# Causal masking of the transposed attention scores: moved from PSUM mask matmuls to a GpSimd select on the exponentiated tile, with the GpSimd stream reordered around it

A Trainium2 kernel in raw Bass, reviewed for correctness before it was run.

## The reference

~~~python
import numpy as np
import jax
import jax.numpy as jnp
def _softmax(x, axis=-1):
    return jax.nn.softmax(x, axis=axis)
def _gelu(x):
    return jax.nn.gelu(x, approximate=True)
def _silu(x):
    return jax.nn.silu(x)
def _sigmoid(x):
    return jax.nn.sigmoid(x)
def _layernorm(x, axis=-1, eps=1e-05):
    m = jnp.mean(x, axis=axis, keepdims=True)
    v = jnp.var(x, axis=axis, keepdims=True)
    return (x - m) / jnp.sqrt(v + eps)
def _scatter_add(tgt, idx, src, axis=0):
    return tgt.at[idx].add(src)
def _segment_sum(src, seg, n):
    return jax.ops.segment_sum(src, seg, n)
kernel_name = 'mk_hybrid_d1_jaxref_r8_493cba'
def setup_inputs(seed: int=0):
    np.random.seed(seed)
    _w = jnp.asarray
    def _L0_attn_a_setup():
        import jax, jax.numpy as jnp
        import numpy as np
        import math
        HIDDEN = 512
        NUM_HEADS = 32
        HEAD_DIM = HIDDEN // NUM_HEADS
        SCALE = 1.0 / HEAD_DIM
        def _alibi_slopes(n_heads: int) -> np.ndarray:
            cp2 = 2 ** math.floor(math.log2(n_heads))
            base = 2 ** (-2 ** (-(math.log2(cp2) - 3)))
            slopes = base ** np.arange(1, cp2 + 1, dtype=np.float32)
            if cp2 != n_heads:
                extra_base = 2 ** (-2 ** (-(math.log2(2 * cp2) - 3)))
                n_rem = min(cp2, n_heads - cp2)
                extra = extra_base ** np.arange(1, 1 + 2 * n_rem, 2, dtype=np.float32)
                slopes = np.concatenate([slopes, extra])
            return slopes.astype(np.float32)
        key = jax.random.key(seed)
        k1, k2, k3, k4, k5 = jax.random.split(key, 5)
        B, S = (2, 256)
        return {'hidden_states': jax.random.normal(k1, (B, S, HIDDEN), dtype=jnp.float32), 'w_attn': jax.random.normal(k2, (HIDDEN, 3 * HIDDEN), dtype=jnp.float32) * 0.02, 'b_attn': jnp.zeros((3 * HIDDEN,), dtype=jnp.float32), 'w_proj': jax.random.normal(k3, (HIDDEN, HIDDEN), dtype=jnp.float32) * 0.02, 'b_proj': jnp.zeros((HIDDEN,), dtype=jnp.float32)}
    _L0_attn_a_in = _L0_attn_a_setup()
    def _L0_attn_b_setup():
        import jax, jax.numpy as jnp
        import numpy as np
        K_FACTOR = 0.5
        key = jax.random.key(seed)
        k1, k2, k3, k4 = jax.random.split(key, 4)
        B, S, H, I = (1, 256, 512, 1376)
        x = jax.random.normal(k1, (B, S, H), dtype=jnp.float32)
        w_gate = jax.random.normal(k2, (I, H), dtype=jnp.float32) * 0.02
        w_up = jax.random.normal(k3, (I, H), dtype=jnp.float32) * 0.02
        w_down = jax.random.normal(k4, (H, I), dtype=jnp.float32) * 0.02
        return {'x': x, 'w_gate': w_gate, 'w_up': w_up, 'w_down': w_down}
    _L0_attn_b_in = _L0_attn_b_setup()
    def _L0_ffn_setup():
        import jax, jax.numpy as jnp
        import numpy as np
        B, S, D = (4, 256, 512)
        NUM_EXPERTS, TOP_K = (3, 2)
        def _expert_outputs(h, w1, b1, w2, b2):
            pre = jnp.einsum('bsd,edf->ebsf', h, w1) + b1[:, None, None, :]
            act = jnp.stack([jnp.tanh(pre[0]), jax.nn.gelu(pre[1], approximate=False), jax.nn.silu(pre[2])])
            return jnp.einsum('ebsf,efd->ebsd', act, w2) + b2[:, None, None, :]
        key = jax.random.key(seed)
        ks = jax.random.split(key, 8)
        scale_in = 1.0 / np.sqrt(D)
        scale_gate = 1.0 / np.sqrt(D + 1)
        return {'h': jax.random.normal(ks[0], (B, S, D), dtype=jnp.float32), 'gate_w': jax.random.uniform(ks[1], (D + 1, NUM_EXPERTS), minval=-scale_gate, maxval=scale_gate, dtype=jnp.float32), 'gate_b': jnp.zeros((NUM_EXPERTS,), dtype=jnp.float32), 'w1': jax.random.uniform(ks[2], (NUM_EXPERTS, D, D), minval=-scale_in, maxval=scale_in, dtype=jnp.float32), 'b1': jnp.zeros((NUM_EXPERTS, D), dtype=jnp.float32), 'w2': jax.random.uniform(ks[3], (NUM_EXPERTS, D, D), minval=-scale_in, maxval=scale_in, dtype=jnp.float32), 'b2': jnp.zeros((NUM_EXPERTS, D), dtype=jnp.float32)}
    _L0_ffn_in = _L0_ffn_setup()
    _d = {'L0_attn_a_hidden_states': _L0_attn_a_in['hidden_states'], 'L0_attn_a_w_attn': _L0_attn_a_in['w_attn'], 'L0_attn_a_b_attn': _L0_attn_a_in['b_attn'], 'L0_attn_a_w_proj': _L0_attn_a_in['w_proj'], 'L0_attn_a_b_proj': _L0_attn_a_in['b_proj'], 'L0_attn_b_w_gate': _L0_attn_b_in['w_gate'], 'L0_attn_b_w_up': _L0_attn_b_in['w_up'], 'L0_attn_b_w_down': _L0_attn_b_in['w_down'], 'L0_ffn_gate_w': _L0_ffn_in['gate_w'], 'L0_ffn_gate_b': _L0_ffn_in['gate_b'], 'L0_ffn_w1': _L0_ffn_in['w1'], 'L0_ffn_b1': _L0_ffn_in['b1'], 'L0_ffn_w2': _L0_ffn_in['w2'], 'L0_ffn_b2': _L0_ffn_in['b2']}
    _x0 = _d['L0_attn_a_hidden_states']
    _d['L0_attn_a_hidden_states'] = jax.random.normal(jax.random.fold_in(jax.random.key(seed), 1), (4, 256, 512), dtype=_x0.dtype)
    del _x0
    return _d
def reference(L0_attn_a_hidden_states, L0_attn_a_w_attn, L0_attn_a_b_attn, L0_attn_a_w_proj, L0_attn_a_b_proj, L0_attn_b_w_gate, L0_attn_b_w_up, L0_attn_b_w_down, L0_ffn_gate_w, L0_ffn_gate_b, L0_ffn_w1, L0_ffn_b1, L0_ffn_w2, L0_ffn_b2):
    def _L0_attn_a_ref(hidden_states, w_attn, b_attn, w_proj, b_proj):
        import jax, jax.numpy as jnp
        import numpy as np
        import math
        HIDDEN = 512
        NUM_HEADS = 32
        HEAD_DIM = HIDDEN // NUM_HEADS
        SCALE = 1.0 / HEAD_DIM
        def _alibi_slopes(n_heads: int) -> np.ndarray:
            cp2 = 2 ** math.floor(math.log2(n_heads))
            base = 2 ** (-2 ** (-(math.log2(cp2) - 3)))
            slopes = base ** np.arange(1, cp2 + 1, dtype=np.float32)
            if cp2 != n_heads:
                extra_base = 2 ** (-2 ** (-(math.log2(2 * cp2) - 3)))
                n_rem = min(cp2, n_heads - cp2)
                extra = extra_base ** np.arange(1, 1 + 2 * n_rem, 2, dtype=np.float32)
                slopes = np.concatenate([slopes, extra])
            return slopes.astype(np.float32)
        B, S, _ = hidden_states.shape
        H, D = (NUM_HEADS, HEAD_DIM)
        qkv = hidden_states @ w_attn + b_attn
        q, k, v = jnp.split(qkv, 3, axis=-1)
        q = q.reshape(B, S, H, D)
        k = k.reshape(B, S, H, D)
        v = v.reshape(B, S, H, D)
        scores = jnp.einsum('bqhd,bkhd->bhqk', q, k) * SCALE
        slopes = jnp.asarray(_alibi_slopes(H))
        pos = jnp.arange(S)
        rel = pos[None, :] - pos[:, None]
        bias = slopes[:, None, None] * rel[None, :, :]
        causal = rel <= 0
        scores = jnp.where(causal[None, None], scores + bias[None], -jnp.inf)
        attn = jax.nn.softmax(scores, axis=-1)
        out = jnp.einsum('bhqk,bkhd->bqhd', attn, v).reshape(B, S, HIDDEN)
        return out @ w_proj + b_proj
    def _L0_attn_b_ref(x, w_gate, w_up, w_down):
        import jax, jax.numpy as jnp
        import numpy as np
        K_FACTOR = 0.5
        s = jax.nn.silu(jnp.einsum('bsh,ih->bsi', x, w_gate))
        B, S, I = s.shape
        k = int(K_FACTOR * I)
        _, idx = jax.lax.top_k(-jnp.abs(s), k)
        flat = s.reshape(B * S, I)
        rows = jnp.arange(B * S)[:, None]
        flat = flat.at[rows, idx.reshape(B * S, k)].set(0.0)
        s = flat.reshape(B, S, I)
        s = s * jnp.einsum('bsh,ih->bsi', x, w_up)
        return jnp.einsum('bsi,hi->bsh', s, w_down)
    def _L0_ffn_ref(h, gate_w, gate_b, w1, b1, w2, b2):
        import jax, jax.numpy as jnp
        import numpy as np
        B, S, D = (4, 256, 512)
        NUM_EXPERTS, TOP_K = (3, 2)
        def _expert_outputs(h, w1, b1, w2, b2):
            pre = jnp.einsum('bsd,edf->ebsf', h, w1) + b1[:, None, None, :]
            act = jnp.stack([jnp.tanh(pre[0]), jax.nn.gelu(pre[1], approximate=False), jax.nn.silu(pre[2])])
            return jnp.einsum('ebsf,efd->ebsd', act, w2) + b2[:, None, None, :]
        b, s, d = h.shape
        vision_len = int(s * 0.3)
        text_strength = jnp.mean(jnp.abs(h[:, vision_len:, :]), axis=(1, 2), keepdims=True)
        vision_strength = jnp.mean(jnp.abs(h[:, :vision_len, :]), axis=(1, 2), keepdims=True)
        modality_ratio = text_strength / (vision_strength + 1e-08)
        modality_ratio = jnp.broadcast_to(modality_ratio, (b, s, 1))
        router_input = jnp.concatenate([h, modality_ratio], axis=-1)
        gate_logits = router_input @ gate_w + gate_b
        gate_scores = jax.nn.softmax(gate_logits, axis=-1)
        top_val, top_idx = jax.lax.top_k(gate_scores, TOP_K)
        top_val = top_val / (jnp.sum(top_val, axis=-1, keepdims=True) + 1e-08)
        expert_out = _expert_outputs(h, w1, b1, w2, b2)
        moe_out = jnp.zeros_like(h)
        batch_idx = jnp.arange(b)
        for i in range(TOP_K):
            j = top_idx[:, 0, i]
            out_i = expert_out[j, batch_idx]
            moe_out = moe_out + top_val[..., i:i + 1] * out_i
        return moe_out
    x = L0_attn_a_hidden_states
    x = x + _L0_attn_a_ref(_layernorm(x, axis=-1), L0_attn_a_w_attn, L0_attn_a_b_attn, L0_attn_a_w_proj, L0_attn_a_b_proj)
    x = x + _L0_ffn_ref(_layernorm(x, axis=-1), L0_ffn_gate_w, L0_ffn_gate_b, L0_ffn_w1, L0_ffn_b1, L0_ffn_w2, L0_ffn_b2)
    x = x + _L0_attn_b_ref(_layernorm(x, axis=-1), L0_attn_b_w_gate, L0_attn_b_w_up, L0_attn_b_w_down)
    x = x + _L0_ffn_ref(_layernorm(x, axis=-1), L0_ffn_gate_w, L0_ffn_gate_b, L0_ffn_w1, L0_ffn_b1, L0_ffn_w2, L0_ffn_b2)
    return x
_drawn_inputs = setup_inputs
def setup_inputs(seed=0):
    import zlib
    import numpy as np
    out = dict(_drawn_inputs(seed))
    spreads = {'L0_attn_a_b_attn': (0.0, 0.1),
     'L0_attn_a_b_proj': (0.0, 0.1),
     'L0_ffn_gate_b': (0.0, 0.1),
     'L0_ffn_b1': (0.0, 0.1),
     'L0_ffn_b2': (0.0, 0.1)}
    factors = {}
    for name, (base, spread) in spreads.items():
        noise = np.random.default_rng([zlib.crc32(name.encode()), seed]).standard_normal(out[name].shape)
        drawn = base * np.exp(spread * noise) if base else spread * noise
        out[name] = jnp.asarray(drawn.astype(out[name].dtype))
    for name, factor in factors.items():
        out[name] = (out[name] * factor).astype(out[name].dtype)
    return out
~~~

## The kernel before

This version passed the check below.

Parts that the change does not touch are left out, as marked.

~~~python
from contextlib import ExitStack
from typing import NamedTuple
import numpy as np
import concourse.bass as bass
from concourse import mybir
F32 = mybir.dt.float32
F32R = mybir.dt.float32r
BF16 = mybir.dt.bfloat16
U16 = mybir.dt.uint16
I32 = mybir.dt.int32
ALU = mybir.AluOpType
ACT = mybir.ActivationFunctionType
AX = mybir.AxisListType
P = 128
NEG = -1.0e30
EPS = 1e-5
TERMS = [(0, 0), (0, 1), (1, 0), (1, 1), (0, 2), (2, 0)]
BIAS_PARTS = 4
MAX_PARTS = 3
FIRST_GUESS = 0.78
STEPS = (0.0011, 0.0011, 0.0010, 0.0008, 0.0006)
LADDER = 8
class Signal:
    def __init__(self, sem, per, base=0):
        self.sem, self.per, self.base = sem, per, base
    def count(self, step, k):
# ... lines 27 to 109 left out
def build(nc, x_in, w_attn, b_attn, w_proj, b_proj, w_gate, w_up, w_down,
          gate_w, gate_b, w1_in, b1_in, w2_in, b2_in, k_alibi, q_alibi, out):
    B, S, D = x_in.shape
    H = k_alibi.shape[1]
    HD = D // H
    KC = D // P
    T = B * S // P
    TB = S // P
    E = w1_in.shape[0]
    I = w_gate.shape[1]
    IC = (I + P - 1) // P
    IM = I // D * D
    IT = I - IM
    G = 4
    NG = H // G
    HT = D // P
    TROWS = len(TERMS) * HD
    SROWS = TROWS + 2 * BIAS_PARTS
    MROWS = SROWS + MAX_PARTS
    SCALE = 1.0 / HD
    KEEP = I - I // 2
    BITS = 31
    AIM = KEEP - LADDER // 2
    VISION = int(S * 0.3)
    GROUPS = ((0, B - 2), (B - 2, B))
    assert TB == 2 and D == 512 and B >= 4
    with ExitStack() as ctx:
        def sem(name):
            return ctx.enter_context(nc.semaphore(name))
        def sig(name, per):
            return Signal(sem(name), per)
        SIZE = {F32: 4, F32R: 4, I32: 4, BF16: 2, U16: 2}
# ... lines 142 to 201 left out
        W = 4 * KC * D * E
        LATE = 2 * W
        FFN_AT = LATE + W
        FFN_SIZE = 41344
        G_AT = FFN_AT + FFN_SIZE
        H_AT = G_AT + W
# ... lines 208 to 214 left out
        actT = sb("actT", [P, KC, S], F32)
        qst = sb("qst", [P, H, S], BF16)
        kst = sb("kst", [P, H, S], BF16)
        v_stage = sb("v_stage", [P, TB, D], F32)
        v_ones = sb("v_ones", [P, TB, H, 2 * HD], F32)
        probs_at = at[0]
        probsT = sb("probsT", [P, 2, 3 * D], F32)
        outT = sb("outT", [P, 2, S], F32)
        o_tok = sb("o_tok", [P, TB, D], F32)
        rden = sb("rden", [P, 2, TB * G], F32)
        maskS = sb("maskS", [P, P], BF16)
        maskT = sb("maskT", [P, P], BF16)
        nmax = sb("nmax", [P, TB, H], F32)
        nmax_r = sb("nmax_r", [P, TB, H], F32)
# ... lines 229 to 231 left out
        NB_ATT = 4 * D
        bias_att = sb("bias_att", [P, NB_ATT], BF16)
        B_ATTN, B_PROJ = 0, 3 * D
# ... lines 235 to 239 left out
        NBIAS = NB_ATT + E * D
# ... lines 241 to 269 left out
        MAIN, TAIL = 4 * KC * IM, 4 * KC * IT
# ... lines 271 to 279 left out
        wdT = sb("wdT", [P, IC, D], F32, arena + LATE)
        assert MAIN + TAIL <= W and 4 * IC * D <= W
        at[0] = arena + H_AT + MAIN
        mlp_s_next = sb("mlp_s_next", [P, I], F32)
# ... lines 284 to 290 left out
        def size_rows(n):
            return (mlp_s_main, mlp_size_main) if n % 2 == 1 else (mlp_s_next, mlp_size_next)
        def turned(n):
            if n % 3 == 2:
                return hT_hi_third[:, :, :], hT_lo_third[:, :, :], hT_all_third[:, :, :]
            return hT_hi[:, n % 3], hT_lo[:, n % 3], hT_all[:, n % 3]
        ps = ctx.enter_context(nc.psum_tensor("ps", [P, 8, 512], F32))
        x_first, x_rest = sem("x_first"), sem("x_rest")
        wqkv_in = [sem(f"wqkv_in{c}") for c in range(KC)]
        wproj_in, alibi_in, bias_in = sem("wproj_in"), sem("alibi_in"), sem("bias_in")
        consts, ident_ok, bits_set = sem("consts"), sem("ident_ok"), sem("bits_set")
        ranks_set, gate_ok = sem("ranks_set"), sem("gate_ok")
        bias_cut, bias_zero, bias_in2 = sem("bias_cut"), sem("bias_zero"), sem("bias_in2")
        stat = sig("stat", 2 * TB)
        rstd_ok = sig("rstd_ok", 2)
        h_ok = sig("h_ok", TB)
        hT_ps = sig("hT_ps", TB)
        hT_ok = sig("hT_ok", TB)
        qkv_ps = sig("qkv_ps", 3 * TB)
        qv_out = sig("qv_out", 2 * TB)
        k_out = sig("k_out", TB)
        tr_ps = sig("tr_ps", 4)
        part1 = sig("part1", 4)
        res1 = sig("res1", 4)
        part2 = sig("part2", 4)
        part3 = sig("part3", 4)
        cuts_out = [sig(f"cuts_out{half}", 16 * 2) for half in range(2)]
        scat = [sig(f"scat{half}", 16 * 2 * len(TERMS)) for half in range(2)]
        GHALF = NG // 2
        v_copy = sig("v_copy", 1)
        s_ps = sig("s_ps", NG)
        max_ok = sig("max_ok", 2 * NG)
        nm_cut = sig("nm_cut", 4)
        nmT_ps = sig("nmT_ps", 1)
        nmT_ok = sig("nmT_ok", 1)
        nm_in = sig("nm_in", 16 * MAX_PARTS)
        sT_ps = sig("sT_ps", NG)
        exp_ok = sig("exp_ok", NG)
        pv_ps = sig("pv_ps", NG)
        outT_ok = sig("outT_ok", NG)
        oTr_ps = sig("oTr_ps", NG)
        rden_ok = sig("rden_ok", NG)
        norm_ok = sig("norm_ok", NG)
        oT_ps = sig("oT_ps", TB)
        oT_ok = sig("oT_ok", TB)
        y_ps = sig("y_ps", TB)
        x_add = sig("x_add", TB)
        norm2 = NormSignals(stat=sig("norm_stat", 2), rstd=sig("norm_rstd", 3))
        norm3, norm4 = norm2.later(T), norm2.later(2 * T)
        rows1 = RowSignals(logit=sig("route_logit", E), mag=sig("route_mag", 1))
        group = GroupSignals(scaled=sig("route_scaled", 2), sums=sig("route_sums", 1), taken=sig("route_taken", 1),
                             shifted=sig("route_shifted", 1), exp=sig("route_exp", 1), rank=sig("route_rank", 1),
                             coef=sig("route_coef", 1))
        route_chain = sem("route_chain")
        route1 = Route(*rows1, [group, group.later(1)])
        route2 = Route(*rows1.later(T), [group.later(2), group.later(3)])
        ffn1 = FFNSignals(row=sig("ffn_row", 1), hT_ps=sig("ffn_hT_ps", 1), hT=sig("ffn_hT", 1),
                          hT_low=sig("ffn_hT_low", 1), pre=sig("ffn_pre", 2), fun=sig("ffn_fun", 4),
                          mix=sig("ffn_mix", 5), aT_ps=sig("ffn_aT_ps", 2), aT=sig("ffn_aT", 2),
                          aT_low=sig("ffn_aT_low", 2), y_ps=sig("ffn_y_ps", 1), y_add=sig("ffn_y_add", 1),
                          b2_add=sig("ffn_b2_add", E))
        ffn2 = ffn1.later(T)
        SLOW = 1 + 4 * BITS + 8
        mlp = MLPSignals(row=sig("mlp_row", 1), hT_ps=sig("mlp_hT_ps", 1), hT=sig("mlp_hT", 2),
                         hT_low=sig("mlp_hT_low", 1), gate=sig("mlp_gate", 1), up=sig("mlp_up", 1),
                         silu=sig("mlp_silu", 1), size=sig("mlp_size", 1), probe=sig("mlp_probe", 2 + 3 * len(STEPS)),
                         pick=sig("mlp_pick", 7), check=sig("mlp_check", 1), prod=sig("mlp_prod", 3),
                         slow=sig("mlp_slow", SLOW), prodT_ps=sig("mlp_prodT_ps", 3), prodT=sig("mlp_prodT", 4),
                         y_ps=sig("mlp_y_ps", 1), y_add=sig("mlp_y_add", 1))
# ... lines 360 to 365 left out
        cuts = nc.dram_tensor("cuts", (2, 2, 3, D // 2, S), BF16, kind="Internal").ap()
# ... lines 367 to 371 left out
        HT_BANK, Y_BANK, AT_BANK = 6, 7, (4, 5)
        FIRST_HT_BANK = 5
        PROD_BANK = (6, 7, 6)
        CHECK_BANK = 7
# ... lines 376 to 380 left out
        def send_maxima(eng, b):
            need(eng, nmT_ok, b, 1)
            for m in range(MAX_PARTS):
                eng.dma_start(qst[SROWS + m:SROWS + m + 1, :, :],
                              nmaxT[m * H:(m + 1) * H, :]).then_inc(nm_in.sem, 16)
        block = ctx.enter_context(nc.Block())
        @block.sync
        def _(sp):
# ... lines 389 to 396 left out
            sp.dma_start(x_sb[:, TB:T, :], x_v[:, TB:T, :]).then_inc(x_rest, 16)
            sp.dma_start(kst[TROWS:MROWS, :, :].bitcast(U16), k_alibi).then_inc(alibi_in, 16)
            sp.dma_start(qst[TROWS:SROWS, :, :].bitcast(U16), q_alibi).then_inc(alibi_in, 16)
            sp.dma_start(gate_row[:, :], gate_w.rearrange("d e -> (d e)").partition_broadcast(P)).then_inc(gate_in, 16)
            sp.dma_start(gate_bias[:, :], gate_b.partition_broadcast(P)).then_inc(gate_in, 16)
# ... lines 402 to 404 left out
            def gather(b):
                for half in range(2):
# ... lines 407 to 413 left out
                    hs = slice(half * H // 2, (half + 1) * H // 2)
                    for side, stack in enumerate((qst, kst)):
                        for t, term in enumerate(TERMS):
                            sp.dma_start(
# ... lines 418 to 453 left out
        def _(pool):
            nc.gpsimd.memset(ident[:, :], 0.0).then_inc(ident_ok, 1)
            nc.gpsimd.memset(neg_half[:, :], -0.5).then_inc(ident_ok, 1)
            pool.wait_ge(ident_ok, 2)
            nc.gpsimd.affine_select(out=ident[:, :], in_=ident[:, :], compare_op=ALU.not_equal, fill=1.0,
                                    base=0, pattern=[[-1, P]], channel_multiplier=1).then_inc(ident_ok, 1)
            nc.gpsimd.memset(ones16[:, :], 1.0).then_inc(ident_ok, 1)
            def constants():
                nc.gpsimd.memset(maskS[:, :], 0.0).then_inc(consts, 1)
                nc.gpsimd.memset(maskT[:, :], 0.0).then_inc(consts, 1)
                nc.gpsimd.memset(vision[:, :], 1.0).then_inc(consts, 1)
                nc.gpsimd.memset(ones32[:, :], 1.0).then_inc(consts, 1)
# ... lines 466 to 469 left out
                nc.gpsimd.memset(v_ones[:, :, :, HD:2 * HD], 1.0).then_inc(consts, 1)
                pool.wait_ge(ident_ok, 3)
                nc.gpsimd.tensor_copy(ident16[:, :], ident[:, :]).then_inc(consts, 1)
                pool.wait_ge(consts, 5)
                nc.gpsimd.affine_select(out=maskS[:, :], in_=maskS[:, :], compare_op=ALU.is_ge, fill=NEG,
                                        base=0, pattern=[[-1, P]], channel_multiplier=1).then_inc(consts, 1)
                nc.gpsimd.affine_select(out=maskT[:, :], in_=maskT[:, :], compare_op=ALU.is_ge, fill=NEG,
                                        base=0, pattern=[[1, P]], channel_multiplier=-1).then_inc(consts, 1)
                nc.gpsimd.affine_select(out=vision[:, :], in_=vision[:, :], compare_op=ALU.is_ge, fill=0.0,
                                        base=VISION - 1, pattern=[[0, P]], channel_multiplier=-1).then_inc(consts, 1)
                nc.gpsimd.affine_select(out=first_row[:, :], in_=first_row[:, :], compare_op=ALU.is_ge, fill=0.0,
                                        base=0, pattern=[[0, P]], channel_multiplier=-1).then_inc(consts, 1)
                pool.wait_ge(consts, 10)
                nc.gpsimd.tensor_tensor(text[:, :], ones32[:, :], vision[:, :], ALU.subtract).then_inc(consts, 1)
                for i in range(1 + LADDER):
                    nc.gpsimd.memset(numbers[:, i:i + 1], float(i)).then_inc(bits_set, 1)
                for i in range(BITS):
                    nc.gpsimd.memset(bits[:, i:i + 1], 1 << (BITS - 1 - i)).then_inc(bits_set, 1)
            def ln(b):
                need(pool, stat, b, 2 * TB)
                nc.gpsimd.tensor_scalar(spread[:, :], moments[:, :, 1], EPS, None, ALU.add).then_inc(rstd_ok.sem, 1)
                need(pool, rstd_ok, b, 1)
                nc.gpsimd.tensor_tensor(rstd[:, :], spread[:, :], neg_half[:, :], ALU.pow).then_inc(rstd_ok.sem, 1)
            def cut(b):
                for f in range(4):
                    side, pair = f % 2, f // 2
                    need(pool, part2, b, f + 1)
                    r = resid[:, f % 2, :].rearrange("p (h t) -> p h t", h=2)
                    nc.gpsimd.tensor_tensor(parts[:, side, pair, 2, :, :], r,
                                            parts[:, side, pair, 1, :, :], ALU.subtract
                                            ).then_inc(part3.sem, 1)
            def values(b):
                need(pool, qv_out, b, 2 * TB)
                need(pool, pv_ps, b - 1, NG)
                nc.gpsimd.tensor_copy(v_ones[:, :, :, 0:HD],
                                      v_stage[:, :, :].rearrange("p j (h d) -> p j h d", d=HD)).then_inc(v_copy.sem, 1)
            def norm_rstd(norm, t):
                need(pool, norm.stat, t, 2)
                need(pool, norm.rstd, t - 1, 3)
                nc.gpsimd.tensor_scalar(ln_spread[:, :], ln_moments[:, t, 1:2], EPS, None,
                                        ALU.add).then_inc(norm.rstd.sem, 1)
                need(pool, norm.rstd, t, 1)
                nc.gpsimd.tensor_tensor(ln_rstd[:, t:t + 1], ln_spread[:, :], neg_half[:, 0:1],
                                        ALU.pow).then_inc(norm.rstd.sem, 1)
                need(pool, norm.rstd, t, 2)
                nc.gpsimd.tensor_scalar(ln_shift[:, t:t + 1], ln_moments[:, t, 0:1], -1.0, ln_rstd[:, t:t + 1],
                                        ALU.mult, ALU.mult).then_inc(norm.rstd.sem, 1)
            def scale_route(norm, route, k):
                first, last = GROUPS[k]
                ts = slice(first * TB, last * TB)
                need(pool, norm.rstd, last * TB - 1, 3)
                need(pool, route.mag, last * TB - 1, 1)
                nc.gpsimd.tensor_tensor(abs_n[:, ts], abs_sum[:, ts], ln_rstd[:, ts],
                                        ALU.mult).then_inc(route.groups[k].scaled.sem, 1)
                need(pool, route.logit, last * TB - 1, E)
                nc.gpsimd.tensor_tensor(logits_n[:, ts, :], logits[:, ts, :],
                                        ln_rstd[:, ts].unsqueeze(2).broadcast_to([P, (last - first) * TB, E]),
                                        ALU.mult).then_inc(route.groups[k].scaled.sem, 1)
            def weight_low(weight, w_high, w_low, use, e):
                need(pool, w_high, use, e + 1)
                raw, low, high = weight
                nc.gpsimd.tensor_tensor(low[:, e], raw[:, e], high[:, e].bitcast(F32),
                                        ALU.subtract).then_inc(w_low.sem, 1)
            ln(0)
            constants()
            cut(0)
            values(0)
            ln(1)
            cut(1)
            values(1)
            for b in range(B - 2):
                ln(b + 2)
                cut(b + 2)
                for j in range(TB):
                    norm_rstd(norm2, b * TB + j)
                values(b + 2)
            scale_route(norm2, route1, 0)
            for t in range((B - 2) * TB, T):
                norm_rstd(norm2, t)
            scale_route(norm2, route1, 1)
            def mlp_low(n):
                need(pool, mlp.hT, n, 2)
                high, low, whole = turned(n)
                nc.gpsimd.tensor_tensor(low, whole, high.bitcast(F32), ALU.subtract).then_inc(mlp.hT_low.sem, 1)
            for n in range(T - 2):
                norm_rstd(norm3, n)
            mlp_low(0)
            norm_rstd(norm3, T - 2)
            mlp_low(1)
            mlp_low(2)
            norm_rstd(norm3, T - 1)
            for n in range(T):
                if n >= 1:
                    norm_rstd(norm4, n - 1)
                if n + 3 < T:
                    mlp_low(n + 3)
                if n == T - 3:
                    scale_route(norm4, route2, 0)
                elif n == T - 2:
                    weight_low(w1_second, w1_high, w1_low, 1, 0)
            norm_rstd(norm4, T - 1)
            scale_route(norm4, route2, 1)
        @block.scalar
        def _(act):
            act.wait_ge(bias_zero, 1)
            for i in range(3):
                row = b_raw[32 * i:32 * i + 1]
                act.dma_start(row[:, B_PROJ:B_PROJ + D], b_proj.rearrange("(a n) -> a n", a=1)).then_inc(bias_in2, 16)
                act.dma_start(row[:, NB_ATT:NB_ATT + E * D], b1_in.rearrange("(a e) n -> a (e n)", a=1)
                              ).then_inc(bias_in2, 16)
            def project(b):
# ... lines 581 to 584 left out
                for j in range(TB):
                    need(act, qkv_ps, b, 3 * j + 1)
                    nc.scalar.mul(qk_tok[:, j, 0:D], work[j % 2], SCALE).then_inc(qv_out.sem, 1)
                    if j < TB - 1:
                        values(b, j)
            def values(b, j):
                need(act, qkv_ps, b, 3 * j + 3)
                nc.scalar.copy(v_stage[:, j, :], work[j % 2]).then_inc(qv_out.sem, 1)
            def maxima(b):
                need(act, nmT_ps, b, 1)
                nc.scalar.copy(nmaxT[0:MAX_PARTS * H, :],
                               work[0].bitcast(BF16)[0:MAX_PARTS * H, 0:S]).then_inc(nmT_ok.sem, 1)
            def cut(b, fs):
                for f in fs:
                    side, pair = f % 2, f // 2
# ... lines 600 to 611 left out
            def attend(b):
                for g in range(NG):
                    need(act, sT_ps, b, g + 1)
                    if g >= 2:
                        need(act, pv_ps, b, g - 1)
                    nc.scalar.activation(probsT[:, g % 2, :].rearrange("p (k n) -> p k n", k=3), slot[g % 2],
                                         ACT.Exp).then_inc(exp_ok.sem, 1)
                    if b == B - 1 and g == 3:
                        route_exp(route1.groups[0], *GROUPS[0])
                    if b >= 1 and g == 5:
                        magnitudes(norm2, route1, (b - 1) * TB)
                if b == B - 1:
                    for n in range(2):
                        normal_row(norm2, n, ffn1.row)
                    ffn_turned(ffn1, 0, FIRST_HT_BANK)
                if b >= 1:
                    magnitudes(norm2, route1, (b - 1) * TB + 1)
                for j in range(TB):
                    need(act, oT_ps, b, j + 1)
# ... lines 631 to 649 left out
            def functions(ffn, n, s):
# ... lines 651 to 653 left out
                if s == 0:
                    nc.scalar.activation(funs[:, 0, 0, :], x, ACT.Tanh).then_inc(ffn.fun.sem, 1)
                    nc.scalar.activation(funs[:, 0, 1, :], x, ACT.Gelu).then_inc(ffn.fun.sem, 1)
                else:
                    nc.scalar.activation(funs[:, 1, 0, :], x, ACT.Gelu).then_inc(ffn.fun.sem, 1)
                    nc.scalar.activation(funs[:, 1, 1, :], x, ACT.Tanh, scale=0.5).then_inc(ffn.fun.sem, 1)
# ... lines 660 to 663 left out
            project(0)
            values(0, TB - 1)
            cut(0, range(4))
            for b in range(B - 1):
                project(b + 1)
                cut(b + 1, (0,))
                values(b + 1, TB - 1)
                maxima(b)
                cut(b + 1, (1, 2, 3))
                attend(b)
            need(act, qkv_ps, B - 1, 3 * TB)
# ... lines 675 to 782 left out
        def _(dve):
            def ln(b):
                for j in range(TB):
                    nc.vector.bn_stats(stats[:, j, :], x_sb[:, b * TB + j, :]).then_inc(stat.sem, 1)
# ... lines 787 to 806 left out
            def maxima(b, between):
                for g in range(NG):
                    need(dve, s_ps, b, g + 1)
                    sl = slot[g % 2]
                    nc.vector.tensor_reduce(nmax[:, 0, g * G:(g + 1) * G],
                                            sl[:, 0, :].rearrange("p (h k) -> p h k", h=G),
                                            AX.X, ALU.max, negate=True).then_inc(max_ok.sem, 1)
                    nc.vector.tensor_reduce(nmax[:, 1, g * G:(g + 1) * G],
                                            sl[:, 1:3, :].rearrange("p s (h k) -> p (s h) k", h=2),
                                            AX.X, ALU.max, negate=True).then_inc(max_ok.sem, 1)
                    between(g)
                need(dve, max_ok, b, 2 * NG)
# ... lines 819 to 1130 left out
            def search_bits(n):
# ... lines 1132 to 1134 left out
                with dve.Fori(0, BITS) as bit:
# ... lines 1136 to 1141 left out
                    nc.vector.tensor_scalar(mlp_flag[:, :], size[:, :], cut_try[:, :].bitcast(F32), None,
                                            ALU.is_ge, ALU.add, accum_out=cut_count[:, :]).then_inc(mlp.slow.sem, 1)
                    after(2)
                    nc.vector.scalar_tensor_tensor(out=cut_add[:, :], in0=cut_count[:, :], scalar=float(KEEP),
# ... lines 1146 to 1160 left out
                link(nc.vector.tensor_scalar(surplus[:, :], cut_count[:, :], -float(KEEP), None, ALU.add))
                link(nc.vector.tensor_scalar(mlp_flag[:, :], size[:, :], cut, None, ALU.is_equal))
                link(nc.vector.tensor_tensor_scan(mlp_prod[:, :], mlp_flag[:, :], mlp_flag[:, :], 0.0,
                                                  ALU.add, ALU.bypass))
                link(nc.vector.scalar_tensor_tensor(out=mlp_flag[:, :], in0=mlp_prod[:, :], scalar=surplus[:, :],
                                                    in1=mlp_flag[:, :], op0=ALU.is_le, op1=ALU.mult))
                link(nc.vector.scalar_tensor_tensor(out=mlp_flag[:, :], in0=size[:, :], scalar=cut,
                                                    in1=mlp_flag[:, :], op0=ALU.is_ge, op1=ALU.subtract))
                link(nc.vector.tensor_tensor(mlp_prod[:, :], rows[:, :], up_ps, ALU.mult))
                link(nc.vector.tensor_tensor(mlp_prod[:, :], mlp_prod[:, :], mlp_flag[:, :], ALU.mult))
# ... lines 1171 to 1177 left out
            def keep_product(n):
                for k in range(3):
                    need(dve, mlp.prodT_ps, n, k + 1)
                    chunks = min(4, IC - 4 * k)
                    if k == 2 and I % P:
                        chunks -= 1
                    nc.vector.tensor_copy(prodT[:, 4 * k:4 * k + chunks, :],
# ... lines 1185 to 1197 left out
            for n in range(T):
                if n >= 1:
                    mlp_add(n - 1)
                if n == T - 1:
                    ffn_low(ffn2, 0, HT_BANK)
                product(n, router.take_sums if n == T - 3 else None)
                keep_product(n)
                if n + 1 < T:
# ... lines 1206 to 1218 left out
        def _(pe):
            def turn_rows(b):
                need(pe, h_ok, b, TB)
                for j in range(TB):
# ... lines 1223 to 1226 left out
                    m.then_inc(hT_ps.sem, 1)
            def project_part(b, j, n, first=False):
                out_ps = work[(3 * j + n) % 2]
                if j == 0 and n == 0:
                    need(pe, hT_ok, b, 1)
                elif j == 0 and n == 1:
                    need(pe, hT_ok, b, 2)
                elif (j, n) in ((0, 2), (1, 1), (1, 2)):
                    need(pe, qv_out, b, {(0, 2): 1, (1, 1): 2, (1, 2): 3}[(j, n)])
                else:
                    need(pe, k_out, b, 1)
                for c in range(KC):
                    if first:
                        pe.wait_ge(wqkv_in[c], 16)
                    nc.tensor.matmul(out_ps, actT[:, c, j * P:(j + 1) * P], wqkv[:, c, n * D:(n + 1) * D],
                                     start=(c == 0), stop=False)
                if first:
                    pe.wait_ge(bias_cut, 6)
                nc.tensor.matmul(out_ps, ones16[0:65, :], bias_att[0:65, B_ATTN + n * D:B_ATTN + (n + 1) * D],
                                 start=False, stop=True).then_inc(qkv_ps.sem, 1)
            def turn(b, fs):
                for f in fs:
# ... lines 1249 to 1254 left out
                    elif f == 2:
                        need(pe, res1, b, 1)
                        need(pe, nmT_ok, b - 1, 1)
                    else:
                        need(pe, res1, b, f - 1)
                    for i in range(2):
# ... lines 1261 to 1265 left out
                    m.then_inc(tr_ps.sem, 1)
            def diagonal(mask, n):
                return mask[:, :].unsqueeze(1).broadcast_to([P, n, P])
            def scores(b, between):
                for g in range(NG):
                    if g % GHALF == 0:
                        need(pe, scat[g // GHALF], b, scat[g // GHALF].per)
                    sl = slot[g % 2]
                    if g >= 2:
                        need(pe, max_ok, b, 2 * (g - 1))
                    nc.tensor.matmul(sl[:, 0, :].rearrange("p (h k) -> p h k", h=G), ident16[:, :], diagonal(maskS, G),
                                     start=True, stop=False, skip_group_check=True)
                    for s in range(2):
                        nc.tensor.matmul(sl[:, 1 + s, :].rearrange("p (h k) -> p h k", h=2)[:, :, P:S], ident16[:, :],
                                         diagonal(maskS, 2), start=True, stop=False, skip_group_check=True)
                    for i in range(G):
                        h = g * G + i
                        nc.tensor.matmul(sl[:, 0, i * P:(i + 1) * P], qst[0:SROWS, h, 0:P],
                                         kst[0:SROWS, h, 0:P], start=False, stop=True, skip_group_check=True)
                        m = nc.tensor.matmul(sl[:, 1 + i // 2, (i % 2) * S:(i % 2 + 1) * S],
                                             qst[0:SROWS, h, P:S], kst[0:SROWS, h, :],
                                             start=False, stop=True, skip_group_check=True)
                    m.then_inc(s_ps.sem, 1)
                    between(g)
            def maxima(b):
                need(pe, nm_cut, b, 4)
                for j in range(TB):
                    m = nc.tensor.transpose(work[0].bitcast(BF16)[0:MAX_PARTS * H, j * P:(j + 1) * P],
                                            nmax_p[:, j, :, :].rearrange("p m h -> p (m h)"), ident16[:, :])
                m.then_inc(nmT_ps.sem, 1)
            def scores_t(b, g):
                sl = slot[g % 2]
                if g >= 2:
                    need(pe, exp_ok, b, g - 1)
                nc.tensor.matmul(sl[:, 0, :].rearrange("p (h k) -> p h k", h=G), ident16[:, :], diagonal(maskT, G),
                                 start=True, stop=False, skip_group_check=True)
                for s in range(2):
                    nc.tensor.matmul(sl[:, 1 + s, :].rearrange("p (h k) -> p h k", h=2)[:, :, 0:P], ident16[:, :],
                                     diagonal(maskT, 2), start=True, stop=False, skip_group_check=True)
                for i in range(G):
                    h = g * G + i
                    nc.tensor.matmul(sl[:, 0, i * P:(i + 1) * P], kst[0:MROWS, h, P:S],
                                     qst[0:MROWS, h, P:S], start=False, stop=True, skip_group_check=True)
                    m = nc.tensor.matmul(sl[:, 1 + i // 2, (i % 2) * S:(i % 2 + 1) * S],
                                         kst[0:MROWS, h, 0:P], qst[0:MROWS, h, :],
                                         start=False, stop=True, skip_group_check=True)
                m.then_inc(sT_ps.sem, 1)
            def weigh(b, g):
                need(pe, exp_ok, b, g + 1)
                o_ps = work[g % 2]
                for i in range(G):
                    h = g * G + i
                    nc.tensor.matmul(o_ps[32 * i:32 * i + 2 * HD, 0:S], v_ones[:, 0, h, :],
                                     probsT[:, g % 2, D + i * S:D + (i + 1) * S],
                                     start=True, stop=False, tile_position=(0, 32 * i), skip_group_check=True)
                for i in range(G):
                    h = g * G + i
                    m = nc.tensor.matmul(o_ps[32 * i:32 * i + 2 * HD, P:S], v_ones[:, 1, h, :],
                                         probsT[:, g % 2, i * P:(i + 1) * P],
                                         start=False, stop=True, tile_position=(0, 32 * i), skip_group_check=True)
                m.then_inc(pv_ps.sem, 1)
            def back(b, g):
                need(pe, outT_ok, b, g + 1)
                for j in range(TB):
                    m = nc.tensor.transpose(work[g % 2][:, S + j * P:S + (j + 1) * P],
                                            outT[:, g % 2, j * P:(j + 1) * P], ident[:, :])
                m.then_inc(oTr_ps.sem, 1)
            def route_sums(route, k, bank, column):
                first_b, last_b = GROUPS[k]
                nb = last_b - first_b
                need(pe, route.groups[k].scaled, 0, 2)
                first = abs_n[:, first_b * TB:last_b * TB:2]
                second = abs_n[:, first_b * TB + 1:last_b * TB:2]
                part = ps[:, bank, column:column + (2 + E) * nb]
                nc.tensor.matmul(part[:, 0:nb], vision[:, :], first, start=True, stop=True, skip_group_check=True)
                nc.tensor.matmul(part[:, nb:2 * nb], text[:, :], first, start=True, stop=False,
                                 skip_group_check=True)
                nc.tensor.matmul(part[:, nb:2 * nb], ones32[:, :], second, start=False, stop=True,
                                 skip_group_check=True)
                nc.tensor.matmul(part[:, 2 * nb:], first_row[:, :], logits_n[:, first_b * TB:last_b * TB:2, :],
                                 start=True, stop=True, skip_group_check=True
                                 ).then_inc(route.groups[k].sums.sem, 1)
            chosen = {}
# ... lines 1349 to 1354 left out
            def ffn_front(ffn, route, w1, use, n):
# ... lines 1356 to 1365 left out
                for s in range(2):
                    e = chosen[b][s]
                    products = [(ffn.hT, hT_hi, high), (ffn.hT, hT_hi, low), (ffn.hT_low, hT_lo, high)]
                    for k, (signal, a, part) in enumerate(products):
                        need(pe, signal, n, 1)
                        for c in range(KC):
                            nc.tensor.matmul(ps[:, 2 * i + s, :], a[:, i, c, :], part[:, e, c, :],
                                             start=(k == 0 and c == 0), stop=False)
                    nc.tensor.matmul(ps[:, 2 * i + s, :], ones16[0:65, :], bias1[0:65, e, :],
                                     start=False, stop=True).then_inc(ffn.pre.sem, 1)
            def ffn_back_turn(ffn, m):
                for s in range(2):
# ... lines 1378 to 1382 left out
            def ffn_back(ffn, w2, use, m):
# ... lines 1384 to 1392 left out
                for k, (s, signal, a, part) in enumerate(products):
                    need(pe, signal, m, s + 1)
                    for c in range(KC):
                        last = nc.tensor.matmul(ps[:, Y_BANK, :], a[:, s, c, :], part[:, e[s], c, :],
                                                start=(k == 0 and c == 0),
                                                stop=(k == len(products) - 1 and c == KC - 1))
                last.then_inc(ffn.y_ps.sem, 1)
            def ffn_pe(ffn, route, w1, w2, use, bank_free, ending):
# ... lines 1401 to 1416 left out
            def attend(b):
                need(pe, nm_in, b, nm_in.per)
                need(pe, v_copy, b, 1)
                for g in range(NG + 2):
                    if g < NG:
                        scores_t(b, g)
                    if 1 <= g <= NG:
                        n = g - 1
                        if n >= 2:
                            need(pe, norm_ok, b, n - 1)
                        elif b == B - 1:
                            need(pe, x_add, b - 1, TB)
                        else:
                            need(pe, res1, b + 1, 4)
                        weigh(b, n)
                    if g >= 2:
                        back(b, g - 2)
                    if g == NG and b == B - 1:
                        ffn_turn(ffn1, 0, FIRST_HT_BANK)
                need(pe, norm_ok, b, NG)
                for j in range(TB):
                    for c in range(KC):
# ... lines 1439 to 1441 left out
                if b == B - 1:
                    ffn_front(ffn1, route1, w1_first, 0, 0)
                for j in range(TB):
                    need(pe, oT_ok, b, j + 1)
                    for c in range(KC):
                        nc.tensor.matmul(work[j], actT[:, c, j * P:(j + 1) * P], wproj[:, c, :],
                                         start=(c == 0), stop=False)
                    nc.tensor.matmul(work[j], ones16[0:65, :], bias_att[0:65, B_PROJ:B_PROJ + D],
                                     start=False, stop=True).then_inc(y_ps.sem, 1)
            pe.wait_ge(ident_ok, 4)
            turn_rows(0)
# ... lines 1453 to 1496 left out
            QS = IM // D + 1
# ... lines 1498 to 1517 left out
            def check(n):
# ... lines 1519 to 1522 left out
                nc.tensor.matmul(check_ps, failed[:, :], ones32[:, 0:1], start=True, stop=True,
                                 skip_group_check=True).then_inc(mlp.check.sem, 1)
            def down(n):
                need(pe, mlp.prod, n, 3)
# ... lines 1527 to 1578 left out
_INS = ["L0_attn_a_hidden_states", "L0_attn_a_w_attn", "L0_attn_a_b_attn", "L0_attn_a_w_proj", "L0_attn_a_b_proj",
        "L0_attn_b_w_gate", "L0_attn_b_w_up", "L0_attn_b_w_down", "L0_ffn_gate_w", "L0_ffn_gate_b",
        "L0_ffn_w1", "L0_ffn_b1", "L0_ffn_w2", "L0_ffn_b2"]
_TURNED = ("L0_attn_b_w_gate", "L0_attn_b_w_up", "L0_attn_b_w_down")
def kernel(**inputs):
# ... lines 1584 to 1588 left out
    B, S, D = arrays["in_" + _INS[0]].shape
    arrays["k_alibi"], arrays["q_alibi"] = alibi_rows(32, S)
    args = [nc.dram_tensor(n, a.shape, mybir.dt.from_np(a.dtype), kind="ExternalInput").ap()
            for n, a in arrays.items()]
    out = nc.dram_tensor("out", (B, S, D), F32, kind="ExternalOutput").ap()
# ... lines 1594 to 1597 left out
~~~

## The change

The transposed score tiles no longer receive the causal mask through three extra identity matmuls per group. Each head's score matmul now opens and closes its own accumulation, ScalarE exponentiates the tile, and GpSimd writes zero wherever the key is later than the query in the two diagonal blocks in `probsT`. A new signal, `causal`, gates the value matmuls. The GpSimd stream is rearranged so that these selects run beside the layernorm, cut and routing work it already carries, which takes load off TensorE.

~~~diff
--- before.py
+++ after.py
@@ -325,8 +325,9 @@
         nmT_ok = sig("nmT_ok", 1)
         nm_in = sig("nm_in", 16 * MAX_PARTS)
         sT_ps = sig("sT_ps", NG)
         exp_ok = sig("exp_ok", NG)
+        causal = sig("causal", 2 * NG)
         pv_ps = sig("pv_ps", NG)
         outT_ok = sig("outT_ok", NG)
         oTr_ps = sig("oTr_ps", NG)
         rden_ok = sig("rden_ok", NG)
@@ -502,8 +503,14 @@
                 need(pool, qv_out, b, 2 * TB)
                 need(pool, pv_ps, b - 1, NG)
                 nc.gpsimd.tensor_copy(v_ones[:, :, :, 0:HD],
                                       v_stage[:, :, :].rearrange("p j (h d) -> p j h d", d=HD)).then_inc(v_copy.sem, 1)
+            def causal_only(b, g):
+                need(pool, exp_ok, b, g + 1)
+                for heads in (probsT[:, g % 2, 0:G * P].rearrange("p (h q) -> p h q", h=G),
+                              probsT[:, g % 2, G * P:3 * G * P].rearrange("p (h q) -> p h q", h=G)[:, :, 0:P]):
+                    nc.gpsimd.affine_select(out=heads, in_=heads, compare_op=ALU.is_ge, fill=0.0, base=0,
+                                            pattern=[[0, G], [1, P]], channel_multiplier=-1).then_inc(causal.sem, 1)
             def norm_rstd(norm, t):
                 need(pool, norm.stat, t, 2)
                 need(pool, norm.rstd, t - 1, 3)
                 nc.gpsimd.tensor_scalar(ln_spread[:, :], ln_moments[:, t, 1:2], EPS, None,
@@ -533,19 +540,21 @@
             ln(0)
             constants()
             cut(0)
             values(0)
-            ln(1)
-            cut(1)
-            values(1)
-            for b in range(B - 2):
-                ln(b + 2)
-                cut(b + 2)
-                for j in range(TB):
-                    norm_rstd(norm2, b * TB + j)
-                values(b + 2)
-            scale_route(norm2, route1, 0)
-            for t in range((B - 2) * TB, T):
+            for b in range(B):
+                if b + 1 < B:
+                    ln(b + 1)
+                    cut(b + 1)
+                else:
+                    scale_route(norm2, route1, 0)
+                for g in range(NG):
+                    causal_only(b, g)
+                    if b >= 1 and g in (2, 3):
+                        norm_rstd(norm2, (b - 1) * TB + g - 2)
+                if b + 1 < B:
+                    values(b + 1)
+            for t in range((B - 1) * TB, T):
                 norm_rstd(norm2, t)
             scale_route(norm2, route1, 1)
             def mlp_low(n):
                 need(pool, mlp.hT, n, 2)
@@ -1296,23 +1305,18 @@
             def scores_t(b, g):
                 sl = slot[g % 2]
                 if g >= 2:
                     need(pe, exp_ok, b, g - 1)
-                nc.tensor.matmul(sl[:, 0, :].rearrange("p (h k) -> p h k", h=G), ident16[:, :], diagonal(maskT, G),
-                                 start=True, stop=False, skip_group_check=True)
-                for s in range(2):
-                    nc.tensor.matmul(sl[:, 1 + s, :].rearrange("p (h k) -> p h k", h=2)[:, :, 0:P], ident16[:, :],
-                                     diagonal(maskT, 2), start=True, stop=False, skip_group_check=True)
                 for i in range(G):
                     h = g * G + i
                     nc.tensor.matmul(sl[:, 0, i * P:(i + 1) * P], kst[0:MROWS, h, P:S],
-                                     qst[0:MROWS, h, P:S], start=False, stop=True, skip_group_check=True)
+                                     qst[0:MROWS, h, P:S], start=True, stop=True, skip_group_check=True)
                     m = nc.tensor.matmul(sl[:, 1 + i // 2, (i % 2) * S:(i % 2 + 1) * S],
                                          kst[0:MROWS, h, 0:P], qst[0:MROWS, h, :],
-                                         start=False, stop=True, skip_group_check=True)
+                                         start=True, stop=True, skip_group_check=True)
                 m.then_inc(sT_ps.sem, 1)
             def weigh(b, g):
-                need(pe, exp_ok, b, g + 1)
+                need(pe, causal, b, 2 * g + 2)
                 o_ps = work[g % 2]
                 for i in range(G):
                     h = g * G + i
                     nc.tensor.matmul(o_ps[32 * i:32 * i + 2 * HD, 0:S], v_ones[:, 0, h, :],
~~~

## The check

The check is the build for the chip, then a run in the instruction-level simulator with its race detector on. The run must end, and the outputs must be finite and agree with the reference within bounds. The ways it can end:

A. it passes
B. a data race: two accesses to the same memory (SBUF, PSUM or DRAM) that nothing orders, a PSUM bank conflict among them
C. a semaphore race: a wait that different increments can meet, or an increment or clear that is not ordered with a wait and can change what the wait sees
D. deadlock or hang: instructions wait on each other for ever, whether the build finds the cycle, the simulator stops, or the run times out
E. NaN or inf turns up in an output or on the way
F. wrong values: finite, but they differ from the reference by more than the check allows
G. a read of memory that was never written or still holds another tile's data, or an access out of bounds
H. the build refuses the kernel: no space, an operand or instruction that the hardware rules do not allow, or a check of the builder such as low-precision accumulation
I. the chip stops the program with an error

## The review, before the run

**Numerics of the exponent (least trusted).** Before the change, `diagonal(maskT, G)` put -1e30 on every future key before `ACT.Exp`. Now the Exp reads raw scores. The row maximum carried by the `MAX_PARTS` rows still comes from `scores`, which keeps `maskS`, so it is the maximum over causal keys only. Future keys are therefore not bounded by it.

The ALiBi term is slope*(k - q), which is positive for k > q. With 32 heads the base is 2^-0.25, so head 0 has slope 0.841 and head 1 has 0.707. Inside a 128-wide diagonal block, k - q reaches 127.

- Head 0 at q=0, k=127 has a bias of 0.841*127 = 106.8.
- The content term is small. q and k entries have a spread near 0.02*sqrt(512) = 0.45, so q·k/16 is about 0.05. The causal maximum of row 0 is its own near-zero score.
- fp32 exp overflows above 88.7. Head 0 crosses this at k - q >= 106, which is 253 pairs per diagonal block. Head 1 crosses it at 126 and 127.

The very first group (b=0, g=0) thus writes +inf into the fp32 `probsT`. `affine_select` with `fill=0.0` would replace those elements before `weigh` reads them, if it is a true select. The inf still exists as an ACT result and as a GpSimd operand. A simulator that checks intermediate values stops there, and a select built from a multiply would give inf*0 = NaN. No visible line clamps the exponent.

**Select geometry.** Partitions are keys. `pattern=[[0, G], [1, P]], channel_multiplier=-1` with `is_ge` keeps q - k >= 0, the same rule that built `maskT`. Columns 0:512 are the k,q in P:S block. Columns 512:1536 split as four heads of 256 queries, and `[:, :, 0:P]` is the other diagonal block. The remaining half (k < P, q >= P) is fully causal. Safe.

**PSUM groups.** Each score matmul now has `start=True, stop=True`. Several starts share a bank, but nothing accumulates later, and starting clears bits, not data. Bank 0 is covered by 4*128 columns and banks 1 and 2 by 2*256 each. Safe.

**Slot reuse.** `scores_t` still waits `need(pe, exp_ok, b, g - 1)`, so the Exp of g-2 has read the slot. GpSimd touches only SBUF here. Safe.

**`probsT` ordering.** ACT writes, then GpSimd waits `need(pool, exp_ok, b, g + 1)`, then PE waits `need(pe, causal, b, 2 * g + 2)`. ACT's rewrite at g waits `need(act, pv_ps, b, g - 1)`, which follows weigh g-2 and hence both selects. The batch edge closes through `oT_ps`. Safe.

**Counts.** Two increments per group over 8 groups equal `causal`'s per of 16. The last wait in a batch is 2*7+2 = 16. Safe.

**GpSimd order.** `ln`, `cut` and `values` keep their relative order. ACT finishes `cut(b + 1, ...)` before `attend(b)`, and PE already needed `res1` of b+1 before its first weighs, so `cut(b+1)` ahead of `causal_only(b, 0)` closes no visible cycle. `values(b+1)` waits `pv_ps` of b after the selects of all eight groups have been issued. `norm_rstd` covers rows 0 to 5 inside b=1..3 and rows 6 and 7 after, once each in order. `scale_route` for group 0 needs rows 0..3, whose rstd is issued by b=2 and whose magnitudes finish in ACT's `attend(2)`. Its logits come from DVE.

**Remaining deadlock doubt.** `norm_rstd` at g=2 and 3 now stands ahead of `causal_only` for g=3 and 4. If DVE produced `norm_stat` for those rows only after handling a later group's `pv_ps`, the engines would lock. That DVE code is not shown. `x_add` of b-1 must precede the first weighs at least in the last batch, which suggests early statistics.

Chances: A 0.17, B 0.02, C 0.01, D 0.08, E 0.67, F 0.02, G 0.01, H 0.01, I 0.01.

Forecast: E

## The result

The version produced NaN or inf.

~~~text
NonfiniteError: dt.float32@ps_set:[[4096, 128], [1, 1536]]_acted has 512 nonfinite elements, 0.26041666666666663%
~~~

## Why

**The fault.** The change removes the mask from the scores before the exponential and puts it back only after. In `scores_t` the three matmuls with `diagonal(maskT, ...)` used to add -1e30 to every key later than the query. They are gone, and the score matmuls now run with `start=True, stop=True`. The line `nc.scalar.activation(probsT[:, g % 2, :]..., slot[g % 2], ACT.Exp)` therefore exponentiates raw scores for future keys too.

Nothing else bounds those scores. The maxima that enter through rows `SROWS` to `MROWS` come from `scores`, which still adds `maskS`. They are maxima over causal keys only, while the ALiBi term, slope*(k - q), is positive and growing for k > q.

**The arithmetic.** With 32 heads the slopes of heads 0 to 3 are 0.841, 0.707, 0.595 and 0.5. fp32 exp overflows above about 88.72. In a 128 by 128 diagonal block, 128 - d pairs have k - q = d.

- Head 0: 0.841*106 = 89.1 overflows and 0.841*105 = 88.3 does not. The pairs from d = 106 to 127 number 22 + 21 + ... + 1 = 253.
- Head 1: 0.707*126 = 89.1 overflows and 0.707*125 = 88.4 does not. The pairs number 2 + 1 = 3.
- Head 2: 0.595*127 = 75.5, which is finite. Every later head has a smaller slope.

That gives 256 per diagonal block, and a tile holds two such blocks per head, so 512. The nearest distances sit at least 0.3 from the threshold. The content terms (spread about 0.05) are too small to be expected to move any pair across.

**The message.** It reports 512 nonfinite elements in a value of 128 by 1536 whose name ends in `_acted`. 1536 is the three banks of one slot, and 512 of 196608 is 0.2604 %. Both the count and the shape match the Exp of a g = 0 group. The run stops at the ACT result, before `causal_only` can write its zeros.

**What has nothing to do with it.** The `causal` signal, the wait in `weigh`, the geometry of the selects and the new GpSimd order play no part in this error. The run stopped before it could vouch for them.

**Smallest repair (not run).** No repair is shown. Mask before the Exp wherever it can overflow, which is g = 0 only. In `scores_t`, keep the three `maskT` matmuls under `if g == 0:` and give the score matmuls `start=(g != 0)`. The other groups can keep the late select, since their steepest slope is head 4's, 0.42, and their largest unmasked exponent is about 0.42*127 = 53.4.

For g = 0 this cures the cause, because the exponent becomes hugely negative again, as in the version that passed. It relies on these slopes and on small content scores. Restoring the masks for every group, as before, relies on neither, but gives up the saving.

**Not settled.** The message does not name the batch. Batch 0 is expected, because the same overflow occurs in every batch and it comes first. Whether `affine_select` would have turned inf into a clean 0.0 is not shown, nor whether the reordered GpSimd stream runs to its end.

## On a chip

The chip would compute the same unbounded exponents, but `causal_only` overwrites exactly those elements with 0.0 before `weigh` reads them, so by the code the output may well be unharmed and only the checker object. If the Exp writes inf there, that needs a select that discards its input rather than doing arithmetic on it, and nothing shown settles this.

## The review in hindsight

The review was right. The deciding step was to ask what the row maximum still bounds: "it is the maximum over causal keys only. Future keys are therefore not bounded by it." It then put numbers to the ALiBi slope: "Head 0 crosses this at k - q >= 106, which is 253 pairs per diagonal block. Head 1 crosses it at 126 and 127."

Adding head 1's 3 pairs and doubling for the two diagonal blocks gives 512, the tool's count exactly. The review stopped short of that total, which costs nothing in the verdict.

It also separated the two questions that are easily merged: whether the final output is right after the select, and whether an inf appears on the way. It placed the failure at the ACT result of group g=0, which the name and the count in the message fit. The deadlock doubt over `norm_rstd` remains untested, since the run stopped first.

## What to carry to other kernels

When a mask moves from before an exponential to after it, recompute the largest exponent over the masked elements too, since a maximum taken over the unmasked ones no longer bounds them. With a position bias such as ALiBi, multiply the steepest slope by the longest masked distance, add the largest content term, and compare with 88.7 for fp32. A later overwrite with zero does not help where the check looks at the activation's own result, as it does here (`_acted`).
